# A change to a kernel

A Trainium2 kernel in raw Bass. Each change is traced through the code before it is run; then its result is given, and at the end why.

## The inputs

The reference program's inputs, by name, type and shape:

~~~text
x: float32 [8, 128, 512]
itok_B_0_23: int32 [8]
L0_cond_W: float32 [512, 512]
L0_cond_b: float32 [512]
L0_cond_lora_As: float32 [32, 512, 16]
L0_cond_lora_Bs: float32 [32, 16, 512]
L0_ffn_base_w: float32 [512, 512]
L0_ffn_base_b: float32 [512]
L0_ffn_A: float32 [64, 512]
L0_ffn_B: float32 [16, 512, 64]
L0_ffn_router_w: float32 [16, 512]
~~~

## The kernel

This version passes the check below. Parts that the changes do not touch are left out, as marked.

~~~python
from contextlib import ExitStack
import concourse.bass as bass
from concourse import mybir
F32 = mybir.dt.float32
F32R = mybir.dt.float32r
I32 = mybir.dt.int32
ALU = mybir.AluOpType
ACT = mybir.ActivationFunctionType
AX_X = mybir.AxisListType.X
P = 128
NT = 8
D = 512
KC = D // P
R = 16
RH = 64
E = 16
SMALL = RH + E
W2N = D + SMALL
MVN = R + W2N
MVA = MVN + R
W2H = W2N // 2
MVH = MVN // 2
BANK = 512
GN = E * RH
GC = GN // P
GH = GC // 2
SLOTS = 32
AL = 2 * KC * R
LORA_SCALE = 2.0
DELTA_SCALE = 0.5
TOPW_EPS = 1e-6
HR = 4 * R
HT = HR + 2
NB = 3
FOLDS = (1, 0, 2, 3)
W_LEFT, W_RIGHT = slice(0, D // 2), slice(D // 2, D)
W2_LEFT, W2_RIGHT = slice(D, D + W2H), slice(D + W2H, D + W2N)
WARM_UP = 11
ACT_TABLES = 2
def adaln_ffn_kernel(nc, x_t, x_n, w_cat, tables, slots, b1, b2, experts, out):
    with ExitStack() as ctx:
        def sb(name, shape, dt=F32):
            return ctx.enter_context(nc.sbuf_tensor(name, shape, dt))
        def bank(name, shape=(P, D)):
            return ctx.enter_context(nc.psum_tensor(name, list(shape), F32))
        def sem(name):
            return ctx.enter_context(nc.semaphore(name))
# ... lines 48 to 50 left out
        w_raw = w_raw_all[:, :].rearrange("p (k n) -> p k n", k=KC)
        lora_raw = sb("lora_raw", [P, NT, AL])
        exp_raw_all = sb("exp_raw_all", [P, GC * D])
        exp_raw = exp_raw_all[:, :].rearrange("p (c n) -> p c n", c=GC)
        slot_row = sb("slot_row", [1, NT], I32)
        b1_col = sb("b1_col", [P, KC])
        b2_row = sb("b2_row", [1, D])
        w_hi_all = sb("w_hi_all", [P, KC * (D + W2N)], F32R)
        w_lo_all = sb("w_lo_all", [P, KC * (D + W2N)], F32R)
        w_hi = w_hi_all[:, :].rearrange("p (k n) -> p k n", k=KC)
# ... lines 61 to 65 left out
        c_hi = sb("c_hi", [P, W2N], F32R)
        c_lo = sb("c_lo", [P, W2N], F32R)
        bias_part = sb("bias_part", [P, W2N])
        bp_hi = sb("bp_hi", [P, W2N], F32R)
        bp_lo = sb("bp_lo", [P, W2N], F32R)
        bias_hi = sb("bias_hi", [HT, W2N], F32R)
        low_row = sb("low_row", [HT, 1])
        c_stack = sb("c_stack", [HT, NT, W2N], F32R)
        e_hi = sb("e_hi", [P, GC, D], F32R)
        e_lo = sb("e_lo", [P, GC, D], F32R)
        x_hi = sb("x_hi", [P, 2, KC, P], F32R)
        x_lo = sb("x_lo", [P, 2, KC, P], F32R)
        ident = sb("ident", [P, P])
        ones = sb("ones", [P, P], F32R)
        zeros = e_hi[:, 0, 0:2 * P]
        h_stack = sb("h_stack", [P, HT])
        ht = sb("ht", [HT, 2, P], F32R)
        h_first = sb("h_first", [P, P])
        ht_first_hi = sb("ht_first_hi", [P, P], F32R)
        ht_first_lo = sb("ht_first_lo", [P, P], F32R)
        routed = sb("routed", [P, 2, SMALL])
        neg_max = sb("neg_max", [P, 1])
        probs = sb("probs", [P, E + 8])
# ... lines 89 to 100 left out
        spill = nc.dram_tensor("spill", (NT, 2, GC, P), F32, kind="Internal").ap()
        pairs = [bank(f"pair{n}", (P, 2 * BANK)) for n in range(4)]
        ps_c = pairs[1]
        ps_b = pairs[2]
        ps_z = pairs[0:2]
        ps_d = [pairs[2][:, 0:BANK], pairs[2][:, BANK:]]
        ps_warm = pairs[3][:, BANK:BANK + 2 * P]
        ps_ht = pairs[3][0:HT, 0:P]
        ps_ht_first = pairs[3][:, 0:P]
        ps_rt = pairs[3][0:SMALL, P:2 * P]
        rest = pairs[3][:, BANK:BANK + E + 8]
        picked = pairs[3][:, BANK + 2 * E:BANK + 3 * E]
        ps_last = [ps_d[1][:, 0:D // 2], pairs[0][:, 0:D // 2]]
        def w2_cols(ps):
            return ps[:, BANK - W2H:BANK + W2H]
        a_cols = (slice(0, R), slice(MVN, MVA))
        z_lora = (BANK - MVH, BANK + MVH - R)
        z_small = (BANK - MVH + R, BANK - MVH)
# ... lines 119 to 128 left out
        in_b = sem("in_b")
# ... lines 130 to 133 left out
        stacked_bias = sem("stacked_bias")
# ... lines 135 to 149 left out
        ch_done = sem("ch_done")
        cl_done = sem("cl_done")
        bias_step = sem("bias_step")
# ... lines 153 to 155 left out
        bh_done = sem("bh_done")
        bias_rows = sem("bias_rows")
        eh_done = sem("eh_done")
        el_pool_done = sem("el_pool_done")
        el_done = sem("el_done")
        warm = sem("warm")
        pe_warm = sem("pe_warm")
        consts = sem("consts")
        low_row_set = sem("low_row_set")
        xh_done = sem("xh_done")
        lah_done = sem("lah_done")
        xl_early = sem("xl_early")
# ... lines 168 to 170 left out
        hh_done = sem("hh_done")
        hl_done = sem("hl_done")
        pe_ht = sem("pe_ht")
        ht_done = sem("ht_done")
        ht_first_done = sem("ht_first_done")
        pe_z = sem("pe_z")
        small_done = sem("small_done")
        max_done = sem("max_done")
# ... lines 179 to 198 left out
        def _(sp):
            def load_w(k):
                sp.dma_start(w_raw[:, k, :], w_cat[k]).then_inc(in_w[k], 16)
            for n, cols in enumerate((W2_LEFT, W2_RIGHT)):
                sp.dma_start(w_raw[:, 0, cols], w_cat[0, :, cols]).then_inc(in_w2_side[n], 16)
            for k in range(1, KC):
                load_w(k)
            sp.dma_start(b1_col[:, :], b1).then_inc(in_b, 16)
            sp.dma_start(b2_row[:, :], b2).then_inc(in_b, 16)
            sp.dma_start(xt_raw[:, 0:2, :], x_t[:, 0:2, :]).then_inc(in_xt[0], 16)
            sp.wait_ge(in_slots, 16)
            for t in range(NT - ACT_TABLES):
                slot = sp.value_load(slot_row[0:1, t:t + 1], min_val=0, max_val=SLOTS - 1)
                src = tables[bass.ds(slot, 1), :, :].rearrange("o p n -> p (o n)")
                sp.dma_start(lora_raw[:, t, :], src).then_inc(in_lora, 16)
            def load_experts(q):
                js = slice(q * GC // 4, (q + 1) * GC // 4)
                sp.dma_start(exp_raw[:, js, :], experts[:, js, :]).then_inc(in_exp[q], 16)
            def load_residual(q):
                ts = slice(2 * q, 2 * q + 2)
                sp.dma_start(xn[:, ts, :], x_n[:, ts, :]).then_inc(in_xn[q], 16)
# ... lines 220 to 227 left out
            def stack_rows(t):
                for part, done, row in ((c_hi, ch_done, 0), (c_lo, cl_done, 2 * R)):
                    sp.wait_ge(done, 1)
                    sp.dma_start(c_stack[row:row + 2 * R, t, :].bitcast(F32),
                                 part[R * t:R * t + R, :].unsqueeze(1).to_broadcast([R, 2, W2N]).bitcast(F32)
                                 ).then_inc(stacked[t], 16)
            for t in range(1, 3):
                stack_rows(t)
            sp.wait_ge(bias_rows, 1)
            sp.dma_start(c_stack[HR:HT, 2:NT, :].bitcast(F32),
                         c_stack[HR:HT, 1:2, :].to_broadcast([2, NT - 2, W2N]).bitcast(F32)
                         ).then_inc(stacked_bias, 16)
            for t in range(3, 5):
                stack_rows(t)
            def spread_routing(t):
                b = t % NB
                sp.wait_ge(wc_done, t + 1)
                sp.dma_start(spill[t].rearrange("a j n -> (a j) n"), weight_cols[:, b, :]).then_inc(spilled[b], 16)
                sp.wait_ge(rt_done, t + 1)
                sp.dma_start(hidden[RH:P, b, :], hidden[0:RH, b, :]).then_inc(doubled[b], 16)
                sp.wait_ge(spilled[b], 16 * (t // NB + 1))
                if t >= NB:
                    sp.wait_ge(g_done, 2 * (t - NB) + 2)
                for a in range(2):
                    sp.dma_start(weight_rows[a * RH:(a + 1) * RH, b, :, :],
                                 spill[t, a].partition_broadcast(RH)).then_inc(spread[b], 16)
            def store(t):
                sp.wait_ge(out_done, t + 1)
                sp.dma_start(out[t], xn[:, t, :]).then_inc(stored, 16)
# ... lines 257 to 276 left out
        def _(pool):
            pool.dma_start(slot_row[:, :], slots).then_inc(in_slots, 16)
            pool.memset(ident[:, :], 0.0).then_inc(consts, 1)
            pool.wait_ge(consts, 1)
            pool.affine_select(out=ident[:, :], in_=ident[:, :], compare_op=ALU.not_equal, fill=1.0,
                               base=0, pattern=[[-1, P]], channel_multiplier=1).then_inc(consts, 1)
            pool.memset(ones[:, :].bitcast(F32), 1.0).then_inc(consts, 1)
            pool.memset(probs[:, E:E + 8], -1.0).then_inc(consts, 1)
            pool.memset(h_stack[:, HR:HT], 1.0).then_inc(consts, 1)
            pool.memset(h_first[:, :], 0.0).then_inc(consts, 1)
            def x_lo_part(t):
                par = t % 2
                pool.wait_ge(xh_done, t + 1)
                pool.tensor_tensor(x_lo[:, par].rearrange("p k n -> p (k n)"), xt_raw[:, t, :],
                                   x_hi[:, par].rearrange("p k n -> p (k n)").bitcast(F32),
                                   ALU.subtract).then_inc(x_done, 1)
            def lora_a_parts(t):
                cols = a_cols[t % 2]
                la = lora_raw[:, t, 0:KC * R].rearrange("p (k r) -> p k r", k=KC)
                pool.wait_ge(in_lora, 16 * NT)
                if t >= 2:
                    pool.wait_ge(pe_first, t - 1)
                pool.tensor_copy(p_hi[:, :, cols], la).then_inc(lah_done, 1)
                pool.wait_ge(lah_done, t + 1)
                pool.tensor_tensor(p_lo[:, :, cols], la, p_hi[:, :, cols].bitcast(F32),
                                   ALU.subtract).then_inc(x_done, 1)
            def split_experts_lo(q):
                js = slice(q * GC // 4, (q + 1) * GC // 4)
                pool.wait_ge(eh_done, q + 1)
                pool.tensor_tensor(e_lo[:, js, :], exp_raw[:, js, :], e_hi[:, js, :].bitcast(F32),
                                   ALU.subtract).then_inc(el_pool_done, 1)
            pool.wait_ge(ph_done, 1)
            lora_a_parts(0)
            lora_a_parts(1)
            x_lo_part(2)
            lora_a_parts(2)
            split_experts_lo(2)
            x_lo_part(3)
            lora_a_parts(3)
            split_experts_lo(3)
            for t in range(4, NT):
                x_lo_part(t)
                lora_a_parts(t)
        @block.scalar
        def _(act):
            for n, cols in enumerate((W_LEFT, W_RIGHT)):
                act.dma_start(w_raw[:, 0, cols], w_cat[0, :, cols]).then_inc(in_w_side[n], 16)
            act.wait_ge(in_w_side[0], 16)
            nc.scalar.activation(w_hi[:, 0, W_LEFT], w_raw[:, 0, W_LEFT], ACT.Copy).then_inc(wh_left, 1)
            act.wait_ge(in_w_side[1], 16)
            nc.scalar.activation(w_hi[:, 0, W_RIGHT], w_raw[:, 0, W_RIGHT], ACT.Copy).then_inc(wh_done, 1)
            act.wait_ge(in_slots, 16)
            for t in range(NT - ACT_TABLES, NT):
# ... lines 330 to 335 left out
            def x_hi_part(t):
                par = t % 2
                if t >= 2:
                    act.wait_ge(pe_x, t - 1)
                nc.scalar.activation(x_hi[:, par].rearrange("p k n -> p (k n)"), xt_raw[:, t, :],
                                     ACT.Copy).then_inc(xh_done, 1)
            def split_experts(q):
                js = slice(q * GC // 4, (q + 1) * GC // 4)
                act.wait_ge(in_exp[q], 16)
                nc.scalar.activation(e_hi[:, js, :], exp_raw[:, js, :], ACT.Copy).then_inc(eh_done, 1)
            def folded_hi(n):
                act.wait_ge(pe_p, n + 1)
                nc.scalar.activation(p_hi[:, FOLDS[n], R:MVN], w2_cols(pairs[FOLDS[n]]),
                                     ACT.Copy).then_inc(ph_done, 1)
# ... lines 350 to 353 left out
            nc.scalar.activation(lb_hi[:, :, :].rearrange("p k (t r) -> p t k r", t=NT),
                                 lora_raw[:, :, KC * R:AL].rearrange("p t (k r) -> p t k r", k=KC),
                                 ACT.Copy).then_inc(lbh_done, 1)
            for n in range(KC):
                folded_hi(n)
            act.wait_ge(pe_warm, 1)
            split_experts(0)
            split_experts(1)
            act.wait_ge(bias_step, KC + 1)
            nc.scalar.activation(bp_hi[:, :], bias_part[:, :], ACT.Copy).then_inc(bph_done, 1)
            act.wait_ge(pe_c, 1)
            nc.scalar.activation(c_hi[:, :], w2_cols(ps_c), ACT.Copy).then_inc(ch_done, 1)
            def lora_first():
                z = z_lora[0]
                act.wait_ge(pe_first, 1)
                act.wait_ge(consts, 6)
                nc.scalar.activation(h_first[:, 0:R], ps_z[0][:, z:z + R], ACT.Copy,
                                     scale=LORA_SCALE).then_inc(hh_done, 1)
            def lora_first_t():
                act.wait_ge(pe_ht, 1)
                nc.scalar.activation(ht_first_hi[:, :], ps_ht_first, ACT.Copy).then_inc(ht_done, 1)
            h_parts = h_stack[:, 0:HR].rearrange("p (a r b) -> p a b r", a=2, b=2)
            def lora_hi(t):
                z = z_lora[t % 2]
                act.wait_ge(pe_first, t + 1)
                if t >= 2:
                    act.wait_ge(pe_ht, t)
                src = ps_z[t % 2][:, z:z + R].unsqueeze(1).to_broadcast([P, 2, R])
                nc.scalar.activation(h_parts[:, :, 0, :].bitcast(F32R), src, ACT.Copy, scale=LORA_SCALE).then_inc(hh_done, 1)
            def lora_t(t):
                act.wait_ge(pe_ht, t + 1)
                if t >= 3:
                    act.wait_ge(pe_z, t - 1)
                nc.scalar.activation(ht[:, t % 2, :], ps_ht, ACT.Copy).then_inc(ht_done, 1)
            def exps(t):
                act.wait_ge(small_done, t + 1)
                act.wait_ge(max_done, t + 1)
                if t >= 1:
                    act.wait_ge(picked_done, t)
                    act.wait_ge(den0_done, t)
                else:
                    act.wait_ge(consts, 6)
                nc.scalar.activation(probs[:, 0:E], routed[:, t % 2, RH:SMALL], ACT.Exp,
                                     bias=neg_max[:, 0:1],
                                     accum_out=prob_sum[:, 0:1]).then_inc(exp_done, 1)
            def routing_rows(t):
                b = t % NB
                act.wait_ge(pe_rt, t + 1)
                if t >= NB:
                    act.wait_ge(spilled[b], 16 * (t // NB))
                    act.wait_ge(g_done, 2 * (t - NB) + 2)
                nc.scalar.activation(weight_cols[:, b, :], ps_rt[RH:SMALL, :], ACT.Copy).then_inc(wc_done, 1)
                nc.scalar.activation(hidden[0:RH, b, :], ps_rt[0:RH, :], ACT.Copy).then_inc(rt_done, 1)
            def g_hi(t, half):
                js = slice(half * GH, (half + 1) * GH)
                act.wait_ge(g_done, 2 * t + half + 1)
                if t >= 2:
                    act.wait_ge(pe_d, t - 1)
                nc.scalar.activation(gt_hi[:, t % 2, js, :], g[:, js, :], ACT.Copy).then_inc(gh_done, 1)
            lora_first()
            split_experts(2)
            lora_first_t()
            act.wait_ge(pe_bias, 1)
            nc.scalar.activation(bias_hi[HR:HT, :], w2_cols(ps_b)[HR:HT, :], ACT.Copy).then_inc(bh_done, 1)
            act.wait_ge(in_xt[1], 16)
            x_hi_part(2)
            lora_hi(1)
            exps(0)
            lora_t(1)
            x_hi_part(3)
            split_experts(3)
            lora_hi(2)
# ... lines 426 to 452 left out
        @block.vector
        def _(dve):
            nc.vector.memset(zeros.bitcast(F32), 0.0).then_inc(warm, 1)
            nc.vector.memset(low_row[HR:HT, :], -1.0).then_inc(low_row_set, 1)
            dve.wait_ge(low_row_set, 1)
            nc.vector.memset(low_row[HR:HR + 1, :], 0.0).then_inc(low_row_set, 1)
            def first_block_hi(n, cols):
                dve.wait_ge(in_w2_side[n], 16)
                nc.vector.tensor_copy(w_hi[:, 0, cols], w_raw[:, 0, cols]).then_inc(wh_first, 1)
            def first_block_lo(cols, done):
                nc.vector.tensor_tensor(w_lo[:, 0, cols], w_raw[:, 0, cols], w_hi[:, 0, cols].bitcast(F32),
                                        ALU.subtract).then_inc(done, 1)
            first_block_hi(0, W2_LEFT)
            dve.wait_ge(wh_first, 1)
# ... lines 467 to 474 left out
            for k in range(1, KC):
# ... lines 476 to 481 left out
                nc.vector.tensor_tensor(w_lo[:, k, 0:D], w_raw[:, k, 0:D], w_hi[:, k, 0:D].bitcast(F32),
                                        ALU.subtract).then_inc(wl_done, 1)
            def x_lo_early(t):
                dve.wait_ge(xh_done, t + 1)
                nc.vector.tensor_tensor(x_lo[:, t].rearrange("p k n -> p (k n)"), xt_raw[:, t, :],
                                        x_hi[:, t].rearrange("p k n -> p (k n)").bitcast(F32),
                                        ALU.subtract).then_inc(xl_early, 1)
            def bias_part_of(k):
                if k == 0:
                    dve.wait_ge(in_b, 32)
                    nc.vector.tensor_scalar(bias_part[:, :], w_raw[:, 0, D:], b1_col[:, 0:1], None,
                                            ALU.mult).then_inc(bias_step, 1)
                    dve.wait_ge(bias_step, 1)
                    nc.vector.tensor_tensor(bias_part[0:1, SMALL:], bias_part[0:1, SMALL:], b2_row[0:1, :],
                                            ALU.add).then_inc(bias_step, 1)
                else:
                    dve.wait_ge(bias_step, k + 1)
                    nc.vector.scalar_tensor_tensor(out=bias_part[:, :], in0=w_raw[:, k, D:],
                                                   scalar=b1_col[:, k:k + 1], in1=bias_part[:, :],
                                                   op0=ALU.mult, op1=ALU.add).then_inc(bias_step, 1)
            def folded_lo(n):
                dve.wait_ge(ph_done, n + 1)
                m = FOLDS[n]
                nc.vector.tensor_tensor(p_lo[:, m, R:MVN], w2_cols(pairs[m]),
                                        p_hi[:, m, R:MVN].bitcast(F32), ALU.subtract).then_inc(pl_done, 1)
            def split_experts_lo(q):
                js = slice(q * GC // 4, (q + 1) * GC // 4)
                dve.wait_ge(eh_done, q + 1)
                nc.vector.tensor_tensor(e_lo[:, js, :], exp_raw[:, js, :], e_hi[:, js, :].bitcast(F32),
                                        ALU.subtract).then_inc(el_done, 1)
            x_lo_early(0)
            x_lo_early(1)
# ... lines 514 to 527 left out
            nc.vector.tensor_tensor(bp_lo[:, :], bias_part[:, :], bp_hi[:, :].bitcast(F32),
                                    ALU.subtract).then_inc(bpl_done, 1)
            dve.wait_ge(ch_done, 1)
            nc.vector.tensor_tensor(c_lo[:, :], w2_cols(ps_c), c_hi[:, :].bitcast(F32),
                                    ALU.subtract).then_inc(cl_done, 1)
            def lora_first_lo():
                dve.wait_ge(ht_done, 1)
                nc.vector.tensor_tensor(ht_first_lo[:, :], ps_ht_first, ht_first_hi[:, :].bitcast(F32),
                                        ALU.subtract).then_inc(ht_first_done, 1)
            def stack_bias():
                dve.wait_ge(bh_done, 1)
                dve.wait_ge(low_row_set, 2)
                nc.vector.scalar_tensor_tensor(out=c_stack[HR:HT, 1, :], in0=bias_hi[HR:HT, :].bitcast(F32),
                                               scalar=low_row[HR:HT, 0:1], in1=w2_cols(ps_b)[HR:HT, :],
                                               op0=ALU.mult, op1=ALU.add).then_inc(bias_rows, 1)
            h_parts = h_stack[:, 0:HR].rearrange("p (a r b) -> p a b r", a=2, b=2)
            def lora_lo(t):
                z = z_lora[t % 2]
                dve.wait_ge(hh_done, t + 1)
                nc.vector.scalar_tensor_tensor(
                    out=h_parts[:, :, 1, :].bitcast(F32R),
                    in0=ps_z[t % 2][:, z:z + R].unsqueeze(1).to_broadcast([P, 2, R]),
                    scalar=LORA_SCALE, in1=h_parts[:, :, 0, :],
                    op0=ALU.mult, op1=ALU.subtract).then_inc(hl_done, 1)
            def read_z(t):
                par = t % 2
                dve.wait_ge(pe_z, t + 1)
                if t >= 2:
                    dve.wait_ge(pe_rt, t - 1)
                if t >= 1:
                    dve.wait_ge(exp_done, t)
                nc.vector.tensor_copy(routed[:, par, :],
                                      ps_z[par][:, z_small[par]:z_base[par]]).then_inc(small_done, 1)
                dve.wait_ge(small_done, t + 1)
                nc.vector.tensor_reduce(neg_max[:, :], routed[:, par, RH:SMALL], AX_X, ALU.max,
                                        negate=True).then_inc(max_done, 1)
                dve.wait_ge(in_xn[t // 2], 16)
                nc.vector.tensor_tensor(xn[:, t, :], ps_z[par][:, z_base[par]:z_base[par] + D], xn[:, t, :],
                                        ALU.add).then_inc(acc_done, 1)
            def route(t):
                dve.wait_ge(consts, 6)
                dve.wait_ge(exp_done, t + 1)
                nc.vector.max(top8[:, :], probs[:, :]).then_inc(top_done, 1)
                dve.wait_ge(top_done, t + 1)
                nc.vector.memset(top8[:, 2:8], -1.0).then_inc(top_cut, 1)
                nc.vector.tensor_scalar(den0[:, :], prob_sum[:, :], TOPW_EPS, top8[:, 0:1],
                                        ALU.mult, ALU.add).then_inc(den0_done, 1)
                dve.wait_ge(top_cut, t + 1)
                nc.vector.match_replace(rest, top8[:, :], probs[:, :], 0.0).then_inc(rest_done, 1)
                dve.wait_ge(den0_done, t + 1)
                nc.vector.tensor_scalar(den[:, :], den0[:, :], top8[:, 1:2], -1.0 / DELTA_SCALE,
                                        ALU.add, ALU.mult).then_inc(den_done, 1)
                dve.wait_ge(rest_done, t + 1)
                nc.vector.tensor_tensor(picked, rest[:, 0:E], probs[:, 0:E],
                                        ALU.subtract).then_inc(picked_done, 1)
                dve.wait_ge(den_done, t + 1)
                nc.vector.reciprocal(rden[:, :], den[:, :]).then_inc(rden_done, 1)
                dve.wait_ge(picked_done, t + 1)
                dve.wait_ge(rden_done, t + 1)
                nc.vector.tensor_scalar(routed[:, t % 2, RH:SMALL].rearrange("p (a j) -> p j a", a=2),
                                        picked.rearrange("p (j a) -> p j a", a=2), rden[:, 0:1],
                                        None, ALU.mult).then_inc(weights_done, 1)
            def weigh(t, half):
                b = t % NB
                js = slice(half * GH, (half + 1) * GH)
                if half == 0:
                    dve.wait_ge(doubled[b], 16 * (t // NB + 1))
                    dve.wait_ge(spread[b], 32 * (t // NB + 1))
                    if t == 0:
                        dve.wait_ge(el_done, 2)
                        dve.wait_ge(el_pool_done, 2)
                if t >= 1:
                    dve.wait_ge(gh_done, 2 * (t - 1) + half + 1)
                    dve.wait_ge(gl_done, 2 * (t - 1) + half + 1)
                nc.vector.tensor_tensor(g[:, js, :], weight_rows[:, b, js, :],
                                        hidden[:, b, :].unsqueeze(1).to_broadcast([P, GH, P]),
                                        ALU.mult).then_inc(g_done, 1)
            def g_lo(t, half):
                js = slice(half * GH, (half + 1) * GH)
                dve.wait_ge(gh_done, 2 * t + half + 1)
                nc.vector.tensor_tensor(gt_lo[:, t % 2, js, :], g[:, js, :],
                                        gt_hi[:, t % 2, js, :].bitcast(F32),
                                        ALU.subtract).then_inc(gl_done, 1)
            def finish(t):
                dve.wait_ge(pe_d, t + 1)
                dve.wait_ge(acc_done, t + 1)
                nc.vector.tensor_tensor(xn[:, t, :], ps_d[t % 2], xn[:, t, :], ALU.add).then_inc(out_done, 1)
            split_experts_lo(0)
            lora_first_lo()
            stack_bias()
            lora_lo(1)
            read_z(0)
# ... lines 620 to 654 left out
        def _(pe):
            def mm(out_ap, lhs, rhs, first, last):
                return nc.tensor.matmul(out_ap, lhs, rhs, start=first, stop=last)
            def halves(pair, lo_col, border, lhs, rhs, first, last):
                mm(pair[:, lo_col:BANK], lhs, rhs[:, 0:border], first, last)
                n = rhs.shape[-1] - border
                return mm(pair[:, BANK:BANK + n], lhs, rhs[:, border:], first, last)
# ... lines 662 to 665 left out
            def fold_pass(m, k, lhs, rhs, first, last):
                return halves(pairs[m], BANK - W2H, W2H, lhs[:, k, m * P:(m + 1) * P],
                              rhs[:, k, D:], first, last)
            def fold_quarter(m, lhs, rhs, out_cols, cols, first):
                mm(pairs[m][:, out_cols], lhs[:, 0, m * P:(m + 1) * P], rhs[:, 0, cols], first, False)
# ... lines 671 to 695 left out
            def fold_last(m):
                fold_pass(m, KC - 1, w_hi, w_hi, False, False)
                fold_pass(m, KC - 1, w_hi, w_lo, False, False)
                fold_pass(m, KC - 1, w_lo, w_hi, False, True).then_inc(pe_p, 1)
# ... lines 700 to 713 left out
            def x_first(t):
                if t < 2:
                    pe.wait_ge(xl_early, t + 1)
                    pe.wait_ge(x_done, t + 1)
                else:
                    pe.wait_ge(x_done, 2 * t)
                if t >= 2:
                    pe.wait_ge(acc_done, t - 1)
                elif t == 1:
                    pe.wait_ge(cl_done, 1)
                out_cols, cols = first_half[t % 2]
                x_side(t, out_cols, cols).then_inc(pe_first, 1)
            def x_other(t):
                out_cols, cols = other_half[t % 2]
                x_side(t, out_cols, cols).then_inc(pe_x, 1)
            def x_side(t, out_cols, cols):
                par = t % 2
                for k in range(KC):
                    if t == 0 and k == 0:
                        pe.wait_ge(pl_done, KC)
                    for n, (lhs, rhs) in enumerate(((x_hi, p_hi), (x_hi, p_lo), (x_lo, p_hi))):
                        last = mm(ps_z[par][:, out_cols], lhs[:, par, k, :], rhs[:, k, cols],
                                  k == 0 and n == 0, k == KC - 1 and n == 2)
                return last
            def bias():
                pe.wait_ge(consts, 6)
                pe.wait_ge(bph_done, 1)
                pe.wait_ge(bpl_done, 1)
                halves(ps_b, BANK - W2H, W2H, ones[:, :], bp_hi[:, :], True, False)
                halves(ps_b, BANK - W2H, W2H, ones[:, :], bp_lo[:, :], False, True).then_inc(pe_bias, 1)
            def lora_first_transpose():
                pe.wait_ge(hh_done, 1)
                pe.wait_ge(consts, 6)
                nc.tensor.transpose(ps_ht_first, h_first[:, :], ident[:, :]).then_inc(pe_ht, 1)
            def lora_first_product():
                border = BANK - z_small[0]
                def part(lhs, rhs, last):
                    nc.tensor.matmul(ps_z[0][:, z_small[0]:BANK], lhs, rhs[:, 0:border],
                                     start=False, stop=last, skip_group_check=True)
                    return nc.tensor.matmul(ps_z[0][:, BANK:BANK + W2N - border], lhs, rhs[:, border:],
                                            start=False, stop=last, skip_group_check=True)
                pe.wait_ge(ht_done, 1)
                pe.wait_ge(ch_done, 1)
                part(ht_first_hi[:, :], c_hi, False)
                pe.wait_ge(cl_done, 1)
                part(ht_first_hi[:, :], c_lo, False)
                pe.wait_ge(ht_first_done, 1)
                part(ht_first_lo[:, :], c_hi, False)
                pe.wait_ge(bias_rows, 1)
                part(ones[HR:HT, :], c_stack[HR:HT, 1, :], True).then_inc(pe_z, 1)
            def lora_transpose(t):
                pe.wait_ge(hh_done, t + 1)
                pe.wait_ge(hl_done, t)
                pe.wait_ge(ht_done, t)
                if t == 1:
                    pe.wait_ge(ht_first_done, 1)
                if t >= 2:
                    pe.wait_ge(rt_done, t - 1)
                nc.tensor.transpose(ps_ht, h_stack[:, :], ident[:, :]).then_inc(pe_ht, 1)
            def lora_product(t):
                par = t % 2
                pe.wait_ge(ht_done, t + 1)
                pe.wait_ge(stacked[t], 32)
                if t == 1:
                    pe.wait_ge(bias_rows, 1)
                else:
                    pe.wait_ge(stacked_bias, 16)
                border = BANK - z_small[par]
                nc.tensor.matmul(ps_z[par][:, z_small[par]:BANK], ht[:, par, :], c_stack[:, t, 0:border],
                                 start=False, stop=True, skip_group_check=True)
                nc.tensor.matmul(ps_z[par][:, BANK:BANK + W2N - border], ht[:, par, :], c_stack[:, t, border:],
                                 start=False, stop=True, skip_group_check=True).then_inc(pe_z, 1)
            def routing_transpose(t):
                pe.wait_ge(weights_done, t + 1)
                if t >= 1:
                    pe.wait_ge(rt_done, t)
                pe.wait_ge(ht_done, min(t + 2, NT))
                nc.tensor.transpose(ps_rt, routed[:, t % 2, :], ident[:, :]).then_inc(pe_rt, 1)
            def experts_product(t, chunks, out_ap, cols):
                par = t % 2
                for c in chunks:
                    if c in (0, GH):
                        pe.wait_ge(gh_done, 2 * t + (1 if c == 0 else 2))
                        pe.wait_ge(gl_done, 2 * t + (1 if c == 0 else 2))
                    for n, (lhs, rhs) in enumerate(((gt_hi, e_hi), (gt_hi, e_lo), (gt_lo, e_hi))):
                        last = mm(out_ap, lhs[:, par, c, :], rhs[:, c, cols],
                                  c == 0 and n == 0, c == GC - 1 and n == 2)
                if chunks[-1] == GC - 1:
                    last.then_inc(pe_d, 1)
            def iteration(t):
                def experts_part(*chunks):
                    experts_product(t, chunks, ps_d[t % 2], slice(0, D))
                if t + 4 < NT:
                    x_other(t + 4)
                if t >= 2:
                    pe.wait_ge(out_done, t - 1)
                experts_part(0)
                if t + 4 < NT:
                    lora_transpose(t + 4)
                experts_part(1, 2, 3)
                if t + NB < NT:
                    routing_transpose(t + NB)
                experts_part(4, 5)
                if t + 4 < NT:
                    lora_product(t + 4)
                experts_part(6)
                if t + 5 < NT:
                    x_first(t + 5)
                experts_part(7)
# ... lines 823 to 842 left out
            routing_transpose(2)
            pe.wait_ge(eh_done, 4)
            pe.wait_ge(el_done, 2)
            pe.wait_ge(el_pool_done, 2)
            for t in range(NT - 1):
                iteration(t)
            pe.wait_ge(acc_done, NT - 1)
# ... lines 850 to 852 left out
def kernel(x, itok_B_0_23, L0_cond_W, L0_cond_b, L0_cond_lora_As, L0_cond_lora_Bs, L0_ffn_base_w,
# ... lines 854 to 875 left out
    aps = [nc.dram_tensor(n, v.shape, mybir.dt.from_np(v.dtype), kind="ExternalInput").ap()
           for n, v in arrays.items()]
    out = nc.dram_tensor("out", (NT, P, D), F32, kind="ExternalOutput").ap()
# ... lines 879 to 882 left out
~~~

## The check

Each version is built for the chip and then run in the instruction-level simulator with its race detector on. The run must end, and the outputs must be finite and agree with the reference within bounds. A version can fail by a data race, a semaphore race, a deadlock, NaN or inf, wrong values, a read of memory that it has not written, or a refusal by the build. The simulator fills memory that was never written with NaN and refuses most reads of bytes that still belong to an earlier tile.

## Change 1, to the kernel above

~~~diff
--- before.py
+++ after.py
@@ -31,11 +31,13 @@
 TOPW_EPS = 1e-6
 HR = 4 * R
 HT = HR + 2
+F_AGAIN, F_LOW, F_BIAS = 32, 64, 96
+FT = F_BIAS + 2
 NB = 3
 FOLDS = (1, 0, 2, 3)
 W_LEFT, W_RIGHT = slice(0, D // 2), slice(D // 2, D)
 W2_LEFT, W2_RIGHT = slice(D, D + W2H), slice(D + W2H, D + W2N)
-WARM_UP = 11
+WARM_UP = 14
 ACT_TABLES = 2
 def adaln_ffn_kernel(nc, x_t, x_n, w_cat, tables, slots, b1, b2, experts, out):
     with ExitStack() as ctx:
@@ -54,7 +56,7 @@
         exp_raw = exp_raw_all[:, :].rearrange("p (c n) -> p c n", c=GC)
         slot_row = sb("slot_row", [1, NT], I32)
         b1_col = sb("b1_col", [P, KC])
-        b2_row = sb("b2_row", [1, D])
+        b2_rows = sb("b2_rows", [P, W2N])
         w_hi_all = sb("w_hi_all", [P, KC * (D + W2N)], F32R)
         w_lo_all = sb("w_lo_all", [P, KC * (D + W2N)], F32R)
         w_hi = w_hi_all[:, :].rearrange("p (k n) -> p k n", k=KC)
@@ -68,9 +70,10 @@
         bias_part = sb("bias_part", [P, W2N])
         bp_hi = sb("bp_hi", [P, W2N], F32R)
         bp_lo = sb("bp_lo", [P, W2N], F32R)
-        bias_hi = sb("bias_hi", [HT, W2N], F32R)
-        low_row = sb("low_row", [HT, 1])
-        c_stack = sb("c_stack", [HT, NT, W2N], F32R)
+        bias_hi = sb("bias_hi", [FT, W2N], F32R)
+        low_row = sb("low_row", [FT, 1])
+        c_stack = sb("c_stack", [FT, NT, W2N], F32R)
+        c_first = c_stack[:, 0, :]
         e_hi = sb("e_hi", [P, GC, D], F32R)
         e_lo = sb("e_lo", [P, GC, D], F32R)
         x_hi = sb("x_hi", [P, 2, KC, P], F32R)
@@ -81,8 +84,7 @@
         h_stack = sb("h_stack", [P, HT])
         ht = sb("ht", [HT, 2, P], F32R)
         h_first = sb("h_first", [P, P])
-        ht_first_hi = sb("ht_first_hi", [P, P], F32R)
-        ht_first_lo = sb("ht_first_lo", [P, P], F32R)
+        ht_first = sb("ht_first", [FT, P], F32R)
         routed = sb("routed", [P, 2, SMALL])
         neg_max = sb("neg_max", [P, 1])
         probs = sb("probs", [P, E + 8])
@@ -106,7 +108,7 @@
         ps_d = [pairs[2][:, 0:BANK], pairs[2][:, BANK:]]
         ps_warm = pairs[3][:, BANK:BANK + 2 * P]
         ps_ht = pairs[3][0:HT, 0:P]
-        ps_ht_first = pairs[3][:, 0:P]
+        ps_ht_first = pairs[3][0:FT, 0:P]
         ps_rt = pairs[3][0:SMALL, P:2 * P]
         rest = pairs[3][:, BANK:BANK + E + 8]
         picked = pairs[3][:, BANK + 2 * E:BANK + 3 * E]
@@ -161,7 +163,9 @@
         warm = sem("warm")
         pe_warm = sem("pe_warm")
         consts = sem("consts")
-        low_row_set = sem("low_row_set")
+        first_set = sem("first_set")
+        first_high = sem("first_high")
+        first_low = sem("first_low")
         xh_done = sem("xh_done")
         lah_done = sem("lah_done")
         xl_early = sem("xl_early")
@@ -172,7 +176,6 @@
         hl_done = sem("hl_done")
         pe_ht = sem("pe_ht")
         ht_done = sem("ht_done")
-        ht_first_done = sem("ht_first_done")
         pe_z = sem("pe_z")
         small_done = sem("small_done")
         max_done = sem("max_done")
@@ -204,7 +207,8 @@
             for k in range(1, KC):
                 load_w(k)
             sp.dma_start(b1_col[:, :], b1).then_inc(in_b, 16)
-            sp.dma_start(b2_row[:, :], b2).then_inc(in_b, 16)
+            sp.wait_ge(first_set, 1)
+            sp.dma_start(b2_rows[0:1, SMALL:], b2).then_inc(in_b, 16)
             sp.dma_start(xt_raw[:, 0:2, :], x_t[:, 0:2, :]).then_inc(in_xt[0], 16)
             sp.wait_ge(in_slots, 16)
             for t in range(NT - ACT_TABLES):
@@ -234,8 +238,8 @@
             for t in range(1, 3):
                 stack_rows(t)
             sp.wait_ge(bias_rows, 1)
-            sp.dma_start(c_stack[HR:HT, 2:NT, :].bitcast(F32),
-                         c_stack[HR:HT, 1:2, :].to_broadcast([2, NT - 2, W2N]).bitcast(F32)
+            sp.dma_start(c_stack[HR:HT, 1:NT, :].bitcast(F32),
+                         c_first[F_BIAS:FT, :].unsqueeze(1).to_broadcast([2, NT - 1, W2N]).bitcast(F32)
                          ).then_inc(stacked_bias, 16)
             for t in range(3, 5):
                 stack_rows(t)
@@ -283,7 +287,6 @@
             pool.memset(ones[:, :].bitcast(F32), 1.0).then_inc(consts, 1)
             pool.memset(probs[:, E:E + 8], -1.0).then_inc(consts, 1)
             pool.memset(h_stack[:, HR:HT], 1.0).then_inc(consts, 1)
-            pool.memset(h_first[:, :], 0.0).then_inc(consts, 1)
             def x_lo_part(t):
                 par = t % 2
                 pool.wait_ge(xh_done, t + 1)
@@ -308,13 +311,12 @@
             pool.wait_ge(ph_done, 1)
             lora_a_parts(0)
             lora_a_parts(1)
-            x_lo_part(2)
-            lora_a_parts(2)
+            for t in range(2, 5):
+                x_lo_part(t)
+                lora_a_parts(t)
             split_experts_lo(2)
-            x_lo_part(3)
-            lora_a_parts(3)
             split_experts_lo(3)
-            for t in range(4, NT):
+            for t in range(5, NT):
                 x_lo_part(t)
                 lora_a_parts(t)
         @block.scalar
@@ -358,20 +360,23 @@
                 folded_hi(n)
             act.wait_ge(pe_warm, 1)
             split_experts(0)
-            split_experts(1)
-            act.wait_ge(bias_step, KC + 1)
+            act.wait_ge(bias_step, KC)
             nc.scalar.activation(bp_hi[:, :], bias_part[:, :], ACT.Copy).then_inc(bph_done, 1)
             act.wait_ge(pe_c, 1)
             nc.scalar.activation(c_hi[:, :], w2_cols(ps_c), ACT.Copy).then_inc(ch_done, 1)
+            act.wait_ge(first_set, 2)
+            act.wait_ge(ch_done, 1)
+            nc.scalar.activation(c_first[0:R, :], c_hi[0:R, :], ACT.Copy).then_inc(first_high, 1)
             def lora_first():
                 z = z_lora[0]
                 act.wait_ge(pe_first, 1)
-                act.wait_ge(consts, 6)
-                nc.scalar.activation(h_first[:, 0:R], ps_z[0][:, z:z + R], ACT.Copy,
-                                     scale=LORA_SCALE).then_inc(hh_done, 1)
+                act.wait_ge(first_set, 6)
+                src = ps_z[0][:, z:z + R].unsqueeze(1).to_broadcast([P, 2, R])
+                nc.scalar.activation(h_first[:, :].rearrange("p (a n) -> p a n", a=2)[:, :, 0:R].bitcast(F32R), src,
+                                     ACT.Copy, scale=LORA_SCALE).then_inc(hh_done, 1)
             def lora_first_t():
                 act.wait_ge(pe_ht, 1)
-                nc.scalar.activation(ht_first_hi[:, :], ps_ht_first, ACT.Copy).then_inc(ht_done, 1)
+                nc.scalar.activation(ht_first[:, :], ps_ht_first, ACT.Copy).then_inc(ht_done, 1)
             h_parts = h_stack[:, 0:HR].rearrange("p (a r b) -> p a b r", a=2, b=2)
             def lora_hi(t):
                 z = z_lora[t % 2]
@@ -392,7 +397,7 @@
                     act.wait_ge(picked_done, t)
                     act.wait_ge(den0_done, t)
                 else:
-                    act.wait_ge(consts, 6)
+                    act.wait_ge(consts, 5)
                 nc.scalar.activation(probs[:, 0:E], routed[:, t % 2, RH:SMALL], ACT.Exp,
                                      bias=neg_max[:, 0:1],
                                      accum_out=prob_sum[:, 0:1]).then_inc(exp_done, 1)
@@ -411,14 +416,15 @@
                     act.wait_ge(pe_d, t - 1)
                 nc.scalar.activation(gt_hi[:, t % 2, js, :], g[:, js, :], ACT.Copy).then_inc(gh_done, 1)
             lora_first()
-            split_experts(2)
+            split_experts(1)
             lora_first_t()
             act.wait_ge(pe_bias, 1)
-            nc.scalar.activation(bias_hi[HR:HT, :], w2_cols(ps_b)[HR:HT, :], ACT.Copy).then_inc(bh_done, 1)
+            nc.scalar.activation(bias_hi[F_BIAS:FT, :], w2_cols(ps_b)[F_BIAS:FT, :], ACT.Copy).then_inc(bh_done, 1)
             act.wait_ge(in_xt[1], 16)
             x_hi_part(2)
             lora_hi(1)
             exps(0)
+            split_experts(2)
             lora_t(1)
             x_hi_part(3)
             split_experts(3)
@@ -453,9 +459,13 @@
         @block.vector
         def _(dve):
             nc.vector.memset(zeros.bitcast(F32), 0.0).then_inc(warm, 1)
-            nc.vector.memset(low_row[HR:HT, :], -1.0).then_inc(low_row_set, 1)
-            dve.wait_ge(low_row_set, 1)
-            nc.vector.memset(low_row[HR:HR + 1, :], 0.0).then_inc(low_row_set, 1)
+            nc.vector.memset(b2_rows[:, :], 0.0).then_inc(first_set, 1)
+            nc.vector.memset(c_first.bitcast(F32), 0.0).then_inc(first_set, 1)
+            nc.vector.memset(h_first[:, :], 0.0).then_inc(first_set, 1)
+            nc.vector.memset(low_row[F_BIAS:FT, :], -1.0).then_inc(first_set, 1)
+            dve.wait_ge(first_set, 4)
+            nc.vector.memset(h_first[:, F_BIAS:FT], 1.0).then_inc(first_set, 1)
+            nc.vector.memset(low_row[F_BIAS:F_BIAS + 1, :], 0.0).then_inc(first_set, 1)
             def first_block_hi(n, cols):
                 dve.wait_ge(in_w2_side[n], 16)
                 nc.vector.tensor_copy(w_hi[:, 0, cols], w_raw[:, 0, cols]).then_inc(wh_first, 1)
@@ -489,16 +499,12 @@
             def bias_part_of(k):
                 if k == 0:
                     dve.wait_ge(in_b, 32)
-                    nc.vector.tensor_scalar(bias_part[:, :], w_raw[:, 0, D:], b1_col[:, 0:1], None,
-                                            ALU.mult).then_inc(bias_step, 1)
-                    dve.wait_ge(bias_step, 1)
-                    nc.vector.tensor_tensor(bias_part[0:1, SMALL:], bias_part[0:1, SMALL:], b2_row[0:1, :],
-                                            ALU.add).then_inc(bias_step, 1)
+                    dve.wait_ge(first_set, 1)
                 else:
-                    dve.wait_ge(bias_step, k + 1)
-                    nc.vector.scalar_tensor_tensor(out=bias_part[:, :], in0=w_raw[:, k, D:],
-                                                   scalar=b1_col[:, k:k + 1], in1=bias_part[:, :],
-                                                   op0=ALU.mult, op1=ALU.add).then_inc(bias_step, 1)
+                    dve.wait_ge(bias_step, k)
+                nc.vector.scalar_tensor_tensor(out=bias_part[:, :], in0=w_raw[:, k, D:], scalar=b1_col[:, k:k + 1],
+                                               in1=(b2_rows if k == 0 else bias_part)[:, :],
+                                               op0=ALU.mult, op1=ALU.add).then_inc(bias_step, 1)
             def folded_lo(n):
                 dve.wait_ge(ph_done, n + 1)
                 m = FOLDS[n]
@@ -530,15 +536,21 @@
             dve.wait_ge(ch_done, 1)
             nc.vector.tensor_tensor(c_lo[:, :], w2_cols(ps_c), c_hi[:, :].bitcast(F32),
                                     ALU.subtract).then_inc(cl_done, 1)
+            dve.wait_ge(first_set, 2)
+            nc.vector.tensor_copy(c_first[F_AGAIN:F_AGAIN + R, :], c_hi[0:R, :]).then_inc(first_high, 1)
+            dve.wait_ge(cl_done, 1)
+            nc.vector.tensor_copy(c_first[F_LOW:F_LOW + R, :], c_lo[0:R, :]).then_inc(first_low, 1)
             def lora_first_lo():
-                dve.wait_ge(ht_done, 1)
-                nc.vector.tensor_tensor(ht_first_lo[:, :], ps_ht_first, ht_first_hi[:, :].bitcast(F32),
-                                        ALU.subtract).then_inc(ht_first_done, 1)
+                z = z_lora[0]
+                dve.wait_ge(hh_done, 1)
+                nc.vector.scalar_tensor_tensor(out=h_first[:, F_AGAIN:F_AGAIN + R].bitcast(F32R),
+                                               in0=ps_z[0][:, z:z + R], scalar=LORA_SCALE, in1=h_first[:, 0:R],
+                                               op0=ALU.mult, op1=ALU.subtract).then_inc(hl_done, 1)
             def stack_bias():
                 dve.wait_ge(bh_done, 1)
-                dve.wait_ge(low_row_set, 2)
-                nc.vector.scalar_tensor_tensor(out=c_stack[HR:HT, 1, :], in0=bias_hi[HR:HT, :].bitcast(F32),
-                                               scalar=low_row[HR:HT, 0:1], in1=w2_cols(ps_b)[HR:HT, :],
+                dve.wait_ge(first_set, 6)
+                nc.vector.scalar_tensor_tensor(out=c_first[F_BIAS:FT, :], in0=bias_hi[F_BIAS:FT, :].bitcast(F32),
+                                               scalar=low_row[F_BIAS:FT, 0:1], in1=w2_cols(ps_b)[F_BIAS:FT, :],
                                                op0=ALU.mult, op1=ALU.add).then_inc(bias_rows, 1)
             h_parts = h_stack[:, 0:HR].rearrange("p (a r b) -> p a b r", a=2, b=2)
             def lora_lo(t):
@@ -565,7 +577,7 @@
                 nc.vector.tensor_tensor(xn[:, t, :], ps_z[par][:, z_base[par]:z_base[par] + D], xn[:, t, :],
                                         ALU.add).then_inc(acc_done, 1)
             def route(t):
-                dve.wait_ge(consts, 6)
+                dve.wait_ge(consts, 5)
                 dve.wait_ge(exp_done, t + 1)
                 nc.vector.max(top8[:, :], probs[:, :]).then_inc(top_done, 1)
                 dve.wait_ge(top_done, t + 1)
@@ -594,8 +606,7 @@
                     dve.wait_ge(doubled[b], 16 * (t // NB + 1))
                     dve.wait_ge(spread[b], 32 * (t // NB + 1))
                     if t == 0:
-                        dve.wait_ge(el_done, 2)
-                        dve.wait_ge(el_pool_done, 2)
+                        dve.wait_ge(el_done, 1)
                 if t >= 1:
                     dve.wait_ge(gh_done, 2 * (t - 1) + half + 1)
                     dve.wait_ge(gl_done, 2 * (t - 1) + half + 1)
@@ -612,8 +623,8 @@
                 dve.wait_ge(pe_d, t + 1)
                 dve.wait_ge(acc_done, t + 1)
                 nc.vector.tensor_tensor(xn[:, t, :], ps_d[t % 2], xn[:, t, :], ALU.add).then_inc(out_done, 1)
+            lora_first_lo()
             split_experts_lo(0)
-            lora_first_lo()
             stack_bias()
             lora_lo(1)
             read_z(0)
@@ -721,6 +732,8 @@
                     pe.wait_ge(acc_done, t - 1)
                 elif t == 1:
                     pe.wait_ge(cl_done, 1)
+                    pe.wait_ge(first_high, 2)
+                    pe.wait_ge(first_low, 1)
                 out_cols, cols = first_half[t % 2]
                 x_side(t, out_cols, cols).then_inc(pe_first, 1)
             def x_other(t):
@@ -736,37 +749,31 @@
                                   k == 0 and n == 0, k == KC - 1 and n == 2)
                 return last
             def bias():
-                pe.wait_ge(consts, 6)
+                pe.wait_ge(consts, 5)
                 pe.wait_ge(bph_done, 1)
                 pe.wait_ge(bpl_done, 1)
                 halves(ps_b, BANK - W2H, W2H, ones[:, :], bp_hi[:, :], True, False)
                 halves(ps_b, BANK - W2H, W2H, ones[:, :], bp_lo[:, :], False, True).then_inc(pe_bias, 1)
             def lora_first_transpose():
                 pe.wait_ge(hh_done, 1)
-                pe.wait_ge(consts, 6)
-                nc.tensor.transpose(ps_ht_first, h_first[:, :], ident[:, :]).then_inc(pe_ht, 1)
+                pe.wait_ge(hl_done, 1)
+                pe.wait_ge(first_set, 5)
+                pe.wait_ge(consts, 5)
+                nc.tensor.transpose(ps_ht_first, h_first[:, 0:FT], ident[:, :]).then_inc(pe_ht, 1)
             def lora_first_product():
                 border = BANK - z_small[0]
-                def part(lhs, rhs, last):
-                    nc.tensor.matmul(ps_z[0][:, z_small[0]:BANK], lhs, rhs[:, 0:border],
-                                     start=False, stop=last, skip_group_check=True)
-                    return nc.tensor.matmul(ps_z[0][:, BANK:BANK + W2N - border], lhs, rhs[:, border:],
-                                            start=False, stop=last, skip_group_check=True)
                 pe.wait_ge(ht_done, 1)
-                pe.wait_ge(ch_done, 1)
-                part(ht_first_hi[:, :], c_hi, False)
-                pe.wait_ge(cl_done, 1)
-                part(ht_first_hi[:, :], c_lo, False)
-                pe.wait_ge(ht_first_done, 1)
-                part(ht_first_lo[:, :], c_hi, False)
+                pe.wait_ge(first_high, 2)
+                pe.wait_ge(first_low, 1)
                 pe.wait_ge(bias_rows, 1)
-                part(ones[HR:HT, :], c_stack[HR:HT, 1, :], True).then_inc(pe_z, 1)
+                nc.tensor.matmul(ps_z[0][:, z_small[0]:BANK], ht_first[:, :], c_first[:, 0:border],
+                                 start=False, stop=True, skip_group_check=True)
+                nc.tensor.matmul(ps_z[0][:, BANK:BANK + W2N - border], ht_first[:, :], c_first[:, border:],
+                                 start=False, stop=True, skip_group_check=True).then_inc(pe_z, 1)
             def lora_transpose(t):
                 pe.wait_ge(hh_done, t + 1)
-                pe.wait_ge(hl_done, t)
+                pe.wait_ge(hl_done, t + 1)
                 pe.wait_ge(ht_done, t)
-                if t == 1:
-                    pe.wait_ge(ht_first_done, 1)
                 if t >= 2:
                     pe.wait_ge(rt_done, t - 1)
                 nc.tensor.transpose(ps_ht, h_stack[:, :], ident[:, :]).then_inc(pe_ht, 1)
@@ -774,14 +781,11 @@
                 par = t % 2
                 pe.wait_ge(ht_done, t + 1)
                 pe.wait_ge(stacked[t], 32)
-                if t == 1:
-                    pe.wait_ge(bias_rows, 1)
-                else:
-                    pe.wait_ge(stacked_bias, 16)
+                pe.wait_ge(stacked_bias, 16)
                 border = BANK - z_small[par]
-                nc.tensor.matmul(ps_z[par][:, z_small[par]:BANK], ht[:, par, :], c_stack[:, t, 0:border],
+                nc.tensor.matmul(ps_z[par][:, z_small[par]:BANK], ht[:, par, :], c_stack[0:HT, t, 0:border],
                                  start=False, stop=True, skip_group_check=True)
-                nc.tensor.matmul(ps_z[par][:, BANK:BANK + W2N - border], ht[:, par, :], c_stack[:, t, border:],
+                nc.tensor.matmul(ps_z[par][:, BANK:BANK + W2N - border], ht[:, par, :], c_stack[0:HT, t, border:],
                                  start=False, stop=True, skip_group_check=True).then_inc(pe_z, 1)
             def routing_transpose(t):
                 pe.wait_ge(weights_done, t + 1)
@@ -795,6 +799,8 @@
                     if c in (0, GH):
                         pe.wait_ge(gh_done, 2 * t + (1 if c == 0 else 2))
                         pe.wait_ge(gl_done, 2 * t + (1 if c == 0 else 2))
+                    if t == 0 and c in (GH, GH + 2):
+                        pe.wait_ge(el_pool_done, (c - GH) // 2 + 1)
                     for n, (lhs, rhs) in enumerate(((gt_hi, e_hi), (gt_hi, e_lo), (gt_lo, e_hi))):
                         last = mm(out_ap, lhs[:, par, c, :], rhs[:, c, cols],
                                   c == 0 and n == 0, c == GC - 1 and n == 2)
@@ -843,7 +849,6 @@
             routing_transpose(2)
             pe.wait_ge(eh_done, 4)
             pe.wait_ge(el_done, 2)
-            pe.wait_ge(el_pool_done, 2)
             for t in range(NT - 1):
                 iteration(t)
             pe.wait_ge(acc_done, NT - 1)
~~~

### Trace

1. Hunks in order.
- Constants: `F_AGAIN, F_LOW, F_BIAS = 32, 64, 96`, `FT = 98`, `WARM_UP = 14`.
- `b2_row` becomes `b2_rows` [128, 592]. `bias_hi`, `low_row` and `c_stack` grow to 98 partitions. `c_first = c_stack[:, 0, :]`.
- `ht_first_hi` and `ht_first_lo` become `ht_first` [98, 128]. `ps_ht_first` is `pairs[3][0:98, 0:128]`.
- Semaphores: `first_set`, `first_high`, `first_low` added; `low_row_set`, `ht_first_done` removed.
- SP: the `b2` DMA waits for `first_set`. The bias broadcast reads `c_first[96:98]` and writes `c_stack[64:66, 1:8]`.
- Pool: the `h_first` memset is removed and the work is reordered.
- ACT: copy into `c_first[0:16]`, new `lora_first`, splits moved, `consts` waits 6 to 5.
- DVE: six memsets, merged `bias_part_of`, two copies into `c_first`, new `lora_first_lo`, `stack_bias` on rows 96:98, `weigh` waits changed.
- PE: new waits, one-pass `lora_first_product`, `el_pool_done` waits moved into `experts_product`.

2. Counts. Pool now increments `consts` five times: ident memset, `affine_select`, `ones`, `probs`, `h_stack`. Every printed wait on it by ACT, DVE or PE is 5. `first_set` reaches 6. `bias_step` gets one increment per k, 4 in total, and ACT waits for `KC` = 4. `hl_done` gains one from `lora_first_lo`, so `lora_lo(t)` brings it to t+1: `lora_transpose(1)` waits 2, `lora_transpose(7)` waits 8. All are reachable. The call sites of `bias_part_of` are left out.

3. `first_set` thresholds. All six increments come from DVE, whose queue the Trainium skill (PSUM — Partial Sum Buffer) states is strict FIFO. The overlapping writes, `h_first[:, 96:98]` over the zeroed `h_first` and `low_row[96:97]` over the -1 fill, stand behind `dve.wait_ge(first_set, 4)`. The thresholds 1, 2 and 5 name `b2_rows`, `c_first` and the ones columns in that order. One engine produces them, so no second source can meet them.

4. `b2_rows`. The memset gives `first_set` 1, SP waits for it, then the DMA writes row 0, columns 80:592. `bias_part_of(0)` waits `in_b` 32, which needs both DMAs complete, and `first_set` 1. It computes `w_raw*b1 + b2_rows` over all 128 partitions, all written. This equals the old two-step result. The memset is DVE's second instruction and depends on nothing from SP, so the new SP wait forms no cycle.

5. `c_first` writers. ACT writes rows 0:16 after `first_set` 2 and `ch_done` 1. DVE writes rows 32:48 from `c_hi[0:16]` after `ch_done` 1, and rows 64:80 from `c_lo[0:16]` after `cl_done` 1. `stack_bias` writes rows 96:98. Starts are 0, 32, 64 and 96, and rows are disjoint. Each DVE copy has one SBUF input, so the two-input quadrant rule does not apply. In `stack_bias`, `in0`, scalar and output all start at 96 and `in1` is PSUM. The `ones` matmul fills all 128 partitions of `ps_b`, so rows 96:98 exist. `first_high` has two producers, ACT and DVE, with one increment each. Both waits on it use 2, which only both increments meet.

6. `h_first`. The rearrange with a=2 gives n=64, so `lora_first` writes columns 0:16 and 64:80 with the high part, after `first_set` 6. `lora_first_lo` waits `hh_done` 1 and writes columns 32:48 as 2·z minus columns 0:16. Its one PSUM tensor input is legal, and the wait keeps it apart from ACT's read of that bank. The transpose waits `hh_done` 1, `hl_done` 1 and `first_set` 5. Input [128, 98] gives output [98, 128]. The product has K = 98: hi·c_hi (0:16), lo·c_hi (32:48), hi·c_lo (64:80), ones·bias (96:98), with zero·zero elsewhere. These are the four old terms.

7. Is `ps_z[0]` written while DVE still reads it? `lora_first_product` waits `ht_done` 1, which follows `pe_ht` 1, which follows `hl_done` 1. That closes the overlapping case. With MVH = 304, `z_lora[0]` = 208 lies in bank 0 of `pairs[0]`. The matmuls of `x_other(0)` target `other_half[0]`, whose definition is left out, as is the PE prologue order. `lora_lo(t)` reads `ps_z` in the same role for later tiles.

8. Removed `ht_first_done`. Its waits were in `lora_first_product` and `lora_transpose(1)`. They guarded DVE's read of `ps_ht_first`, and that read is gone. ACT's read remains, and `lora_transpose(1)` waits `ht_done` 1 for it.

9. Bias broadcast. SP waits `bias_rows` 1, then reads tile 0, rows 96:98, and writes rows 64:66 of tiles 1 to 7. `stack_rows` writes rows 0:64 of those tiles, and the memset covers tile 0 only, so the writes are disjoint. `lora_product(t)` reads `c_stack[0:66, t]` after `stacked[t]` 32 and `stacked_bias` 16, now including t=1. Rows 66:98 of tiles 1 to 7 stay unwritten and are unread.

10. Deadlock on DVE. The order is `lora_first_lo` (needs `hh_done` 1, hence `pe_first` 1), `split_experts_lo(0)` (`eh_done` 1, early on ACT), then `stack_bias`. `x_first(1)` needs `first_high` 2 and `first_low` 1, both produced before those. ACT's `split_experts` order stays 0, 1, 2, 3, so `eh_done` keeps its meaning. `split_experts_lo(1)` on DVE needs `eh_done` 2, which comes right after `lora_first`; its call site is left out.

11. Deadlock on Pool. `split_experts_lo(2)` now follows `x_lo_part(4)` and `lora_a_parts(4)`, which need `xh_done` 5 and `pe_first` 3. `x_first(4)` is in the prologue, since `iteration(0)` issues `x_first(5)`, and it needs nothing from `el_pool_done`. `iteration(0)` waits `el_pool_done` 1 at c=4 and 2 at c=6, and Pool reaches both before `x_lo_part(5)`. `x_first(5)` waits `x_done` 10, counted as: lora 0 and 1 give 2, t=2..4 give 8, t=5 gives 10. `lora_a_parts(5)` needs `pe_first` 4, available from the prologue. Quarter 2 is chunks 4 and 5, quarter 3 is chunks 6 and 7, so the `e_lo` reads are covered.

12. Why did `weigh(0, 0)` wait for `el_done` 2 and `el_pool_done` 2? It writes `g` and reads `weight_rows` and `hidden`, and it uses no expert data by name. Such waits suggest that `g` is a view of `exp_raw_all`; the definition lies in lines 89 to 100, left out. By size, `g` is [128, 8, 128], 1024 floats per partition. Quarter 0 of `exp_raw` is 2·512 = 1024 floats. The new wait `el_done` 1 covers exactly the readers of quarter 0: DVE's subtract and, through `eh_done` 1, ACT's copy. This is consistent if `g` occupies that quarter. A placement in quarter 2 or 3 would race with Pool's delayed reads; the printed lines do not decide this.

13. Space. Partition growth costs no bytes per partition. `b2_rows` adds 320 bytes and one 512-byte buffer goes.

14. Weighing. No certain fault is found in the printed lines. The possible ones are a race on the storage behind `g` (step 12), a PSUM bank overlap in the unseen prologue (step 7), and a builder objection to the 98-row operands. The riskiest visible new access is the PE read of `c_first`, written by two engines. It is closed by `pe.wait_ge(first_high, 2)`, `pe.wait_ge(first_low, 1)` and `pe.wait_ge(bias_rows, 1)`. The version is expected to pass.

Verdict before the run: it passes the check (chance of passing: 66 in 100).

### Result

The version passed the check.

## Why change 1 passed

A near version failed with a data race:

~~~text
PsumBankConflict: PSUM bank conflict (core 0): DVE READ(pair1) and the earlier Activation READ(pair1) both use PSUM bank 2, partitions 0-31, and nothing orders them: the earlier instruction is Activation instruction #21 and engine DVE is only synchronized with Activation instructions through #19.
Prior Instruction I-397 : ACT Activation out=[dt.float32r@c_stack_set+151552:[[4736, 16], [1, 592]]] in=[dt.float32@pair1_set+216:[[1024, 16], [1, 592]], 0, 1, 0] func=ActivationFunctionType.Copy  update:S[first_high]++1
[cut]
~~~

From that version to this one:

~~~diff
--- before.py
+++ after.py
@@ -366,6 +366,6 @@
             nc.scalar.activation(c_hi[:, :], w2_cols(ps_c), ACT.Copy).then_inc(ch_done, 1)
             act.wait_ge(first_set, 2)
-            for row in (0, F_AGAIN):
-                nc.scalar.activation(c_first[row:row + R, :], w2_cols(ps_c)[0:R, :], ACT.Copy).then_inc(first_high, 1)
+            act.wait_ge(ch_done, 1)
+            nc.scalar.activation(c_first[0:R, :], c_hi[0:R, :], ACT.Copy).then_inc(first_high, 1)
             def lora_first():
                 z = z_lora[0]
@@ -537,7 +537,8 @@
             nc.vector.tensor_tensor(c_lo[:, :], w2_cols(ps_c), c_hi[:, :].bitcast(F32),
                                     ALU.subtract).then_inc(cl_done, 1)
-            dve.wait_ge(first_high, 1)
-            nc.vector.tensor_tensor(c_first[F_LOW:F_LOW + R, :], w2_cols(ps_c)[0:R, :],
-                                    c_first[0:R, :].bitcast(F32), ALU.subtract).then_inc(first_low, 1)
+            dve.wait_ge(first_set, 2)
+            nc.vector.tensor_copy(c_first[F_AGAIN:F_AGAIN + R, :], c_hi[0:R, :]).then_inc(first_high, 1)
+            dve.wait_ge(cl_done, 1)
+            nc.vector.tensor_copy(c_first[F_LOW:F_LOW + R, :], c_lo[0:R, :]).then_inc(first_low, 1)
             def lora_first_lo():
                 z = z_lora[0]
~~~

The easiest place to break was the filling of `c_first` from the matmul result in `ps_c`, which is `pairs[1]`. Here that result keeps two readers only in the printed lines: ACT's copy into `c_hi`, which increments `ch_done`, and DVE's `c_lo` subtract behind `dve.wait_ge(ch_done, 1)`. The three new copies read SBUF: ACT reads `c_hi[0:R, :]` after `act.wait_ge(ch_done, 1)`, and DVE reads `c_hi[0:R, :]` and, after `dve.wait_ge(cl_done, 1)`, `c_lo[0:R, :]`.

The near version copied `w2_cols(ps_c)[0:R, :]` on ACT into rows 0 and `F_AGAIN`. The message names I-397, which writes `c_stack` from `pair1_set+216` (`BANK - W2H` = 512 − 296 = 216), 16 partitions, updating `first_high`. DVE was synchronized only through #19, while that read is #21. The DVE instruction is cut off. The numbers identify it. The output offset 151552 is 32 · 4736, row `F_AGAIN`, so #21 is the second copy and #20 the first. A DVE instruction behind `dve.wait_ge(first_high, 1)` would be synchronized through #20. One synchronized only through #19 stands before that wait: it is the `c_lo` subtract, which waits for `ch_done` alone.

The rule comes from the message and from the Trainium skill (PSUM — Partial Sum Buffer): two engines on one bank and quadrant collide, reads against reads included. The simulator pass settles nothing about the chip, where this was not run.

The trace in hindsight. The forecast was right. Step 5 decided it: it traced each copy into `c_first` with its wait and named the SBUF sources of the two DVE copies, but never stated that keeping these copies off `ps_c` avoids an ACT–DVE bank conflict. Step 14 ranked a different access as riskiest. Step 8 was incomplete on the `ht_first_done` waits, which it gave only as guards of DVE's read of `ps_ht_first`. The one in `lora_first_product` also ordered PE's read of `ht_first_lo` after DVE's write, and that buffer is gone too, so the conclusion held.

Steps 2, 7, 10 and 11 rested on left-out call sites or the PE prologue. Step 12 guessed that `g` lies in quarter 0 of `exp_raw`. The result settles the three doubts of step 14 for this check: no race on `g`, no bank overlap in the prologue, no refusal of the 98-row operands.

To carry over. When a change adds copies of a matmul result on both ScalarE and VectorE, list every reader of that PSUM bank and quadrant and check that a wait orders each pair across engines, reads included. A copy taken from the SBUF version adds no PSUM reader.
